# A change to a kernel

A Trainium2 kernel in Tile for eight cores. Each change is traced through the code before it is run; then its result is given, and at the end why.

## The inputs

From the reference program:

~~~python
kernel_name = 'mk_sandwich_d1_jaxref_r4_2a57c9'
_drawn_inputs = setup_float32
def setup_float32(seed: int=0):
    np.random.seed(seed)
    _w = jnp.asarray
    def _L0_attn_setup():
        import math
        import jax, jax.numpy as jnp
        import numpy as np
        NUM_HEAD = 16
        BLOCK_SIZE = 512
        def get_slopes(n):
            def pow2(n):
                start = 2 ** (-2 ** (-(math.log2(n) - 3)))
                return [start * start ** i for i in range(n)]
            if math.log2(n).is_integer():
                return pow2(n)
            c = 2 ** math.floor(math.log2(n))
            return pow2(c) + get_slopes(2 * c)[0::2][:n - c]
        key = jax.random.key(0)
        ks = jax.random.split(key, 5)
        B, T, C = (4, 512, 256)
        x = jax.random.normal(ks[0], (B, T, C), dtype=jnp.float32)
        Wq = 0.02 * jax.random.normal(ks[1], (C, C), dtype=jnp.float32)
        Wk = 0.02 * jax.random.normal(ks[2], (C, C), dtype=jnp.float32)
        Wv = 0.02 * jax.random.normal(ks[3], (C, C), dtype=jnp.float32)
        Wo = 0.02 * jax.random.normal(ks[4], (C, C), dtype=jnp.float32)
        return {'x': x, 'Wq': Wq, 'Wk': Wk, 'Wv': Wv, 'Wo': Wo}
    _L0_attn_in = _L0_attn_setup()
    def _L0_ffn_setup():
        import jax, jax.numpy as jnp
        import numpy as np
        B, S, H, I, E, TOP_K = (1, 512, 256, 512, 8, 2)
        key = jax.random.key(0)
        ks = jax.random.split(key, 6)
        x = jax.random.normal(ks[0], (B, S, H), dtype=jnp.float32)
        Wr = jax.random.normal(ks[1], (H, E), dtype=jnp.float32) * (1.0 / np.sqrt(H))
        br = jnp.zeros((E,), dtype=jnp.float32)
        W1 = jax.random.normal(ks[2], (E, H, I), dtype=jnp.float32) * (1.0 / np.sqrt(H))
        W3 = jax.random.normal(ks[3], (E, H, I), dtype=jnp.float32) * (1.0 / np.sqrt(H))
        W2 = jax.random.normal(ks[4], (E, I, H), dtype=jnp.float32) * (1.0 / np.sqrt(I))
        return {'x': x, 'Wr': Wr, 'br': br, 'W1': W1, 'W3': W3, 'W2': W2}
    _L0_ffn_in = _L0_ffn_setup()
    _d = {'L0_attn_x': _L0_attn_in['x'], 'L0_attn_Wq': _L0_attn_in['Wq'], 'L0_attn_Wk': _L0_attn_in['Wk'], 'L0_attn_Wv': _L0_attn_in['Wv'], 'L0_attn_Wo': _L0_attn_in['Wo'], 'L0_ffn_Wr': _L0_ffn_in['Wr'], 'L0_ffn_br': _L0_ffn_in['br'], 'L0_ffn_W1': _L0_ffn_in['W1'], 'L0_ffn_W3': _L0_ffn_in['W3'], 'L0_ffn_W2': _L0_ffn_in['W2']}
    _x0 = _d['L0_attn_x']
    _d['L0_attn_x'] = jax.random.normal(jax.random.fold_in(jax.random.key(0), 1), (1, 4096, 256), dtype=_x0.dtype)
    del _x0
    return _d
def setup_float32(seed=0):
    import zlib
    import numpy as np
    out = dict(_drawn_inputs(seed))
    spreads = {'L0_ffn_br': (0.0, 0.1)}
    factors = {}
    for name, (base, spread) in spreads.items():
        noise = np.random.default_rng([zlib.crc32(name.encode()), seed]).standard_normal(out[name].shape)
        drawn = base * np.exp(spread * noise) if base else spread * noise
        out[name] = jnp.asarray(drawn.astype(out[name].dtype))
    for name, factor in factors.items():
        out[name] = (out[name] * factor).astype(out[name].dtype)
    return out
def setup_inputs():
    return {k: jnp.asarray(v).astype(jnp.bfloat16) for k, v in setup_float32(0).items()}
~~~

## The kernel

This version passes the check below.

~~~python
import math
import ml_dtypes
import numpy as np
import concourse.bass as bass
from concourse import mybir
F32 = mybir.dt.float32
F16 = mybir.dt.float16
BF16 = mybir.dt.bfloat16
U32 = mybir.dt.uint32
ALU = mybir.AluOpType
ACTF = mybir.ActivationFunctionType
AX = mybir.AxisListType
NH, HD, T, C, E, I = 16, 16, 4096, 256, 8, 512
NQ = T // 8
SLOPES = [2.0 ** (-0.5 * (h + 1)) for h in range(NH)]
VS = 1.0 / 16.0
BMAX = 2.0
WIN = 2 * BMAX + 12.0
VG = 4 * 4 * (HD + 1)
VF = VG + 8
CF = C + 8
ORDER = (1, 3, 2, 0)
WAFTER = 6
BUDGET = 1
KR = 28
def input_shard_spec():
    return {}
def _pieces(v):
    out = []
    v = np.asarray(v, np.float64)
    for _ in range(3):
        p = v.astype(np.float32).astype(ml_dtypes.bfloat16)
        out.append(p)
        v = v - p.astype(np.float64)
    return out
def _tables():
    j = np.arange(T)
    jl = j % 64
    jh = j - jl
    kb = np.ones((12, T), ml_dtypes.bfloat16)
    for i in range(3):
        kb[3 + 2 * i] = jh
        kb[4 + 2 * i] = jl
    qb = np.zeros((4, 9, 4, NQ), ml_dtypes.bfloat16)
    t = np.arange(NQ)
    for g in range(4):
        for hq in range(4):
            s = SLOPES[4 * g + hq]
            for i, p in enumerate(_pieces(-s * 8 * t)):
                qb[hq, i, g] = p
            for i, p in enumerate(_pieces(s)):
                qb[hq, 3 + 2 * i, g] = p
                qb[hq, 4 + 2 * i, g] = p
    mask = np.zeros((8, 128, 128), ml_dtypes.bfloat16)
    sel = np.zeros((128, 16), ml_dtypes.bfloat16)
    p = np.arange(128)
    for hq in range(4):
        for u in range(16):
            sel[32 * hq + u, u] = 1
            for c in range(8):
                mask[c, 32 * hq + u] = np.where(p > 8 * u + c, -1e30, 0.0)
    cen = np.eye(C) - 1.0 / C
    blk = np.zeros((128, 32), ml_dtypes.bfloat16)
    for hq in range(4):
        blk[32 * hq : 32 * hq + 32, 8 * hq : 8 * hq + 8] = 1
    far = (np.arange(1024)[None, :] - 8 * p[:, None]).astype(np.float16)
    return kb, qb, mask, sel, cen.astype(ml_dtypes.bfloat16), blk, far
def _pieces_of(a, h, windowed):
    n = NQ
    if windowed:
        n = 16 + math.ceil(WIN / SLOPES[h] / 8)
    bins, cur, used = [], [], 0
    for kc in range(8 * a + 8):
        q0 = max(0, 16 * kc - 128 * a)
        q1 = min(128, 16 * kc + n - 128 * a)
        while q1 > q0:
            room = 512 - used
            if room == 0 or (kc >= 8 * a and q0 == 16 * kc - 128 * a and room < 16):
                bins.append((h, cur, used))
                cur, used = [], 0
                continue
            w = min(room, q1 - q0)
            cur.append((kc, q0, q0 + w, used))
            used += w
            q0 += w
    bins.append((h, cur, used))
    return bins
def _slots(a, windowed):
    slots, rest = [], []
    def width(todo, h):
        return (-len(todo[h]), -todo[h][0][2], h)
    for g in (3, 2, 1, 0):
        todo = {h: _pieces_of(a, h, windowed) for h in range(4 * g, 4 * g + 4)}
        used = []
        while True:
            left = sorted((h for h in todo if todo[h]), key=lambda h: width(todo, h))
            if len(left) < 2:
                break
            fresh = [h for h in left if h not in used]
            two = fresh[:2] if len(fresh) >= 2 else left[:2]
            slots.append([todo[h].pop(0) for h in two])
            used = two if len(fresh) >= 2 and not used else []
        for h in todo:
            rest += todo[h]
    while rest:
        one = rest.pop(0)
        other = next((o for o in rest if o[0] % 4 != one[0] % 4), None)
        if other is not None:
            rest.remove(other)
        slots.append([one] + ([other] if other else []))
    return slots
def _runs(starts):
    out, i = [], 0
    while i < len(starts):
        if i + 1 == len(starts):
            out.append((starts[i], 16, 1))
            break
        step, k = starts[i + 1] - starts[i], 2
        while i + k < len(starts) and starts[i + k] - starts[i + k - 1] == step:
            k += 1
        out.append((starts[i], step, k))
        i += k
    return out
def kernel(tc, ins, outs):
    nc = tc.nc
    x, wq, wk, wv, wo = (ins["L0_attn_" + n] for n in ("x", "Wq", "Wk", "Wv", "Wo"))
    wr, br, w1, w3, w2 = (ins["L0_ffn_" + n] for n in ("Wr", "br", "W1", "W3", "W2"))
    out = outs[0]
    groups = [list(range(8))]
    kb_np, qb_np, mask_np, sel_np, cen_np, blk_np, far_np = _tables()
    kb_d = nc.inline_tensor(kb_np, name="kbias")
    qb_d = nc.inline_tensor(qb_np, name="qbias")
    mask_d = nc.inline_tensor(mask_np, name="cmask")
    sel_d = nc.inline_tensor(sel_np, name="csel")
    cen_d = nc.inline_tensor(cen_np, name="ccen")
    blk_d = nc.inline_tensor(blk_np, name="cblk")
    far_d = nc.inline_tensor(far_np, name="cfar")
    idb_d = nc.inline_tensor(np.eye(128).astype(ml_dtypes.bfloat16), name="idb")
    id16_d = nc.inline_tensor(np.eye(128, dtype=np.float16), name="id16")
    id32_d = nc.inline_tensor(np.eye(128, dtype=np.float32), name="id32")
    iota_d = nc.inline_tensor(np.tile(np.arange(8, dtype=np.float32), (128, 1)), name="iota8")
    core_d = nc.inline_tensor(np.broadcast_to(np.arange(8, dtype=np.float32)[:, None, None], (8, 128, 1)).copy(), name="corec")
    pid = nc.sync.partition_id()
    from contextlib import ExitStack
    with ExitStack() as st:
        st.enter_context(tc.manual_schedule(engines={mybir.EngineType.PE, mybir.EngineType.Activation, mybir.EngineType.DVE}))
        cst = st.enter_context(tc.sbuf_pool(name="cst", bufs=1))
        wkp = st.enter_context(tc.sbuf_pool(name="wkp", bufs=3))
        pp = st.enter_context(tc.sbuf_pool(name="pp", bufs=6))
        early = ExitStack()
        stp = early.enter_context(tc.sbuf_pool(name="stp", bufs=1))
        sps = st.enter_context(tc.psum_pool(name="sps", bufs=2))
        ops = st.enter_context(tc.psum_pool(name="ops", bufs=1))
        gps = st.enter_context(tc.psum_pool(name="gps", bufs=2))
        def misc(shape, dt):
            return gps.tile(shape, dt, name="gu", tag="gu")
        xf = x[:, :, :].rearrange("o t d -> (o t) d")
        xk = stp.tile([128, 4, C], BF16, name="xk")
        xq = cst.tile([128, 4, C], BF16, name="xq")
        nc.sync.dma_start(
            out=xk[:], in_=xf.rearrange("(r i p) d -> r p i d", r=8, i=4)[bass.ds(pid, 1)].rearrange("o p i d -> (o p) i d")
        )
        wk_s = stp.tile([128, 2, C], BF16, name="wk_s")
        wv_s = stp.tile([128, 2, C], BF16, name="wv_s")
        wq_s = stp.tile([128, 2, C], BF16, name="wq_s")
        wo_s = cst.tile([128, 2, C], BF16, name="wo_s")
        cen = stp.tile([128, 2, C], BF16, name="cen")
        idb = cst.tile([128, 128], BF16, name="idbs")
        id16 = cst.tile([128, 128], F16, name="id16s")
        id32 = cst.tile([128, 128], F32, name="id32s")
        nc.scalar.dma_start(out=wk_s[:], in_=wk[:, :].rearrange("(k p) m -> p k m", p=128))
        nc.scalar.dma_start(out=cen[:], in_=cen_d[:, :].rearrange("(k p) m -> p k m", p=128))
        nc.scalar.dma_start(out=idb[:], in_=idb_d[:, :])
        nc.gpsimd.dma_start(out=wq_s[:], in_=wq[:, :].rearrange("(k p) m -> p k m", p=128))
        nc.gpsimd.dma_start(out=wv_s[:], in_=wv[:, :].rearrange("(k p) m -> p k m", p=128))
        nc.sync.dma_start(
            out=xq[:], in_=xf.rearrange("(a p r) d -> r p a d", a=4, p=128)[bass.ds(pid, 1)].rearrange("o p a d -> (o p) a d")
        )
        blk = stp.tile([128, 32], BF16, name="blk")
        warm = cst.tile([1, 8], F32, name="warm")
        nc.vector.memset(warm[:], 0.0)
        nc.scalar.activation(warm[:], warm[:], ACTF.Exp)
        kall = cst.tile([128, 4, T], BF16, name="kall")
        vall = cst.tile([128, 4, 8, VF], F16, name="vall")
        qb = stp.tile([128, 4, NQ], BF16, name="qb")
        mhalf = cst.tile([128, 8], F32, name="mhalf")
        nc.gpsimd.memset(mhalf[:], -0.5)
        nc.gpsimd.memset(qb[:], 0.0)
        for hq in range(4):
            nc.sync.dma_start(out=kall[32 * hq + 16 : 32 * hq + 28, 3, :], in_=kb_d[:, :])
        for hq in range(4):
            nc.sync.dma_start(out=qb[32 * hq + 16 : 32 * hq + 25, :, :], in_=qb_d[hq])
        sel = cst.tile([128, 16], BF16, name="sel")
        nc.sync.dma_start(out=sel[:], in_=sel_d[:, :])
        mask = cst.tile([128, 128], BF16, name="mask")
        nc.sync.dma_start(out=mask[:], in_=mask_d[bass.ds(pid, 1), :, :].rearrange("o p u -> (o p) u"))
        core = cst.tile([128, 1], F32, name="core")
        nc.sync.dma_start(out=core[:], in_=core_d[bass.ds(pid, 1), :, :].rearrange("o p u -> (o p) u"))
        nc.sync.dma_start(out=blk[:], in_=blk_d[:, :])
        for g in (2, 1, 0):
            for hq in range(4):
                nc.sync.dma_start(out=kall[32 * hq + 16 : 32 * hq + 28, g, :], in_=kb_d[:, :])
        nc.sync.dma_start(out=wo_s[:], in_=wo[:, :].rearrange("(k p) m -> p k m", p=128))
        nc.sync.dma_start(out=id32[:], in_=id32_d[:, :])
        nc.sync.dma_start(out=id16[:], in_=id16_d[:, :])
        iota8 = cst.tile([128, 8], F32, name="iota8s")
        nc.sync.dma_start(out=iota8[:], in_=iota_d[:, :])
        wr_s = cst.tile([128, 2, E], BF16, name="wr_s")
        nc.sync.dma_start(out=wr_s[:], in_=wr[:, :].rearrange("(k p) m -> p k m", p=128))
        br_s = cst.tile([128, E], BF16, name="br_s")
        nc.sync.dma_start(out=br_s[:], in_=br.rearrange("(o e) -> o e", o=1).to_broadcast([128, E]))
        w1_s = cst.tile([128, E, 2, I], BF16, name="w1_s")
        w3_s = cst.tile([128, E, 2, I], BF16, name="w3_s")
        w2_s = cst.tile([128, E, 4, C], BF16, name="w2_s")
        one16 = cst.tile([1, 512], F16, name="one16")
        ones1 = cst.tile([128, 1], F16, name="ones1")
        wkp_s = stp.tile([128, 2, NH, 32], F16, name="wkp_s")
        wqp_s = stp.tile([128, 2, NH, 32], F16, name="wqp_s")
        wvp_s = stp.tile([128, 2, C], F16, name="wvp_s")
        nc.vector.memset(wkp_s[:], 0.0)
        nc.vector.memset(wqp_s[:], 0.0)
        nc.vector.memset(one16[:], 0.0)
        nc.vector.memset(ones1[:], 1.0)
        vloc = stp.tile([128, 4, VF], F16, name="vloc")
        nc.gpsimd.memset(vloc[:], 1.0)
        vl4 = vloc[:, :, 0:VG].rearrange("p g (i h d) -> p g i h d", i=4, h=4)
        va = vall[:, :, :, 0:VG].rearrange("p g r (i h d) -> p g r i h d", i=4, h=4)
        def centred(w, dst, padded):
            ps = sps.tile([128, 2, 512], F32, name="sp", tag="sp")
            for mb in range(2):
                for k in range(2):
                    nc.tensor.matmul(ps[:, mb, 0:C], lhsT=cen[:, k, 128 * mb : 128 * mb + 128], rhs=w[:, k, :], start=k == 0, stop=k == 1)
            if padded:
                nc.scalar.mul(dst[:, :, :, 0:HD], ps[:, :, 0:C].rearrange("p k (h d) -> p k h d", h=NH), 16.0)
            else:
                nc.scalar.mul(dst[:], ps[:, :, 0:C], 16.0)
        def rstd(mv, eps, name, n=1):
            ve = wkp.tile([128, n], F32, name="ve", tag="ve")
            nc.vector.tensor_scalar_add(ve[:], mv[:, :, 1], eps)
            r = wkp.tile([128, n], F32, name="rs", tag="rs")
            nc.gpsimd.tensor_tensor(r[:], ve[:], mhalf[:, 0:n], ALU.pow)
            return r
        def turn(xt, name):
            xT = stp.tile([128, 2, NQ], BF16, name="xT" + name)
            for k in range(2):
                tp = misc([128, NQ], BF16)
                for i in range(4):
                    nc.tensor.transpose(tp[:, 128 * i : 128 * i + 128], xt[:, i, 128 * k : 128 * k + 128], idb[:])
                nc.scalar.copy(xT[:, k, :], tp[:])
            return xT
        def stats(xt, mv):
            s6 = wkp.tile([128, 4, 6], F32, name="s64", tag="s64")
            for i in range(4):
                nc.vector.bn_stats(s6[:, i, :], xt[:, i, :])
            for i in range(4):
                nc.vector.bn_aggr(mv[:, i, :], s6[:, i, :])
        def halves(r, name):
            hl = wkp.tile([128, 2, 4], BF16, name="hl" + name)
            nc.vector.tensor_copy(hl[:, 0, :], r[:])
            nc.vector.tensor_tensor(hl[:, 1, :], r[:], hl[:, 0, :], ALU.subtract)
            return hl
        def along(hl, rb):
            for i in range(4):
                for u in range(2):
                    nc.tensor.matmul(
                        rb[:, 128 * i : 128 * i + 128], lhsT=hl[:, u, i : i + 1].to_broadcast([128, 128]), rhs=idb[:],
                        start=u == 0, stop=u == 1,
                    )
        def proj_mm(w, xT, g, ps):
            for k in range(2):
                nc.tensor.matmul(ps, lhsT=w[:, k, 4 * g : 4 * g + 4, :], rhs=xT[:, k, :], start=k == 0, stop=k == 1)
        def scale(dst, ps, sc, rb):
            nc.vector.scalar_tensor_tensor(dst, ps, sc, rb[:], ALU.mult, ALU.mult)
        def norm2(sq, g, ps):
            nc.tensor.matmul(ps[32 * g : 32 * g + 32, :], lhsT=blk[:], rhs=sq[:], start=True, stop=True, tile_position=(0, 32 * g))
        kloc = stp.tile([128, 4, NQ], BF16, name="kloc")
        qraw = stp.tile([128, 4, NQ], BF16, name="qraw")
        qh = cst.tile([128, 4, NQ], BF16, name="qh")
        mvk = wkp.tile([128, 4, 2], F32, name="mvk")
        mvq = wkp.tile([128, 4, 2], F32, name="mvq")
        heat = misc([128, 512], F32)
        for _ in range(4):
            nc.tensor.matmul(
                heat[:], lhsT=wkp_s[:, 0, 0:4, :], rhs=wkp_s[:, 0].rearrange("p h r -> p (h r)"), start=True, stop=True
            )
        centred(wk_s, wkp_s, True)
        xkT = turn(xk, "k")
        stats(xk, mvk)
        rk = rstd(mvk, 1e-5, "k", 4)
        k3 = ops.tile([128, NQ], F32, name="k3ps", tag="o")
        proj_mm(wkp_s, xkT, 3, k3[:])
        centred(wq_s, wqp_s, True)
        k3s = stp.tile([128, NQ], F32, name="raw", tag="raw")
        nc.scalar.copy(k3s[:], k3[:])
        xqT = turn(xq, "q")
        stats(xq, mvq)
        ka = sps.tile([128, 2, 512], F32, name="sp", tag="sp")
        proj_mm(wkp_s, xkT, 2, ka[:, 0, :])
        hlk = halves(rk, "k")
        rv = wkp.tile([128, 4], F32, name="rv")
        nc.vector.tensor_scalar_mul(rv[:], rk[:], VS / 16)
        rbk = ops.tile([128, NQ], F32, name="rbk", tag="y")
        along(hlk, rbk)
        rq = rstd(mvq, 1e-5, "q", 4)
        scale(kloc[:, 3, :], k3s[:], 1 / 16, rbk)
        centred(wv_s, wvp_s, False)
        q3 = ops.tile([128, NQ], F32, name="q3ps", tag="o")
        proj_mm(wqp_s, xqT, 3, q3[:])
        hlq = halves(rq, "q")
        q3s = stp.tile([128, NQ], F32, name="raw", tag="raw")
        nc.scalar.copy(q3s[:], q3[:])
        rbq = misc([128, NQ], F32)
        along(hlq, rbq)
        rbks = stp.tile([128, NQ], F32, name="rbks")
        nc.scalar.copy(rbks[:], rbk[:])
        proj_mm(wkp_s, xkT, 1, ka[:, 1, :])
        scale(qraw[:, 3, :], q3s[:], 1 / 64, rbq)
        nc.vector.tensor_tensor(qh[:, 3, :], qraw[:, 3, :], qb[:, 3, :], ALU.add)
        scale(kloc[:, 2, :], ka[:, 0, :], 1 / 16, rbks)
        vps = []
        for i2 in range(2):
            if i2 == 0:
                ps = misc([128, 2, C], F32)[:]
            else:
                ps = sps.tile([128, 2, 512], F32, name="sp", tag="sp")[:, 0, :].rearrange("p (b c) -> p b c", b=2)
            for b in range(2):
                for k in range(2):
                    nc.tensor.matmul(
                        ps[:, b, :], lhsT=xkT[:, k, 128 * (2 * i2 + b) : 128 * (2 * i2 + b) + 128], rhs=wvp_s[:, k, :],
                        start=k == 0, stop=k == 1,
                    )
            vps.append(ps)
        rbqs = stp.tile([128, NQ], F32, name="rbqs")
        for i in range(4):
            src = vps[i // 2][:, i % 2, :].rearrange("p (g h d) -> p g h d", g=4, h=4)
            nc.scalar.mul(vl4[:, :, i, :, 0:HD], src, rv[:, i : i + 1])
        nc.scalar.copy(rbqs[:], rbq[:])
        k0 = ops.tile([128, NQ], F32, name="k0ps", tag="o")
        proj_mm(wkp_s, xkT, 0, k0[:])
        q2 = ops.tile([128, NQ], F32, name="q2ps", tag="y")
        proj_mm(wqp_s, xqT, 2, q2[:])
        q1 = misc([128, NQ], F32)
        proj_mm(wqp_s, xqT, 1, q1[:])
        q0 = misc([128, NQ], F32)
        proj_mm(wqp_s, xqT, 0, q0[:])
        scale(kloc[:, 1, :], ka[:, 1, :], 1 / 16, rbks)
        scale(kloc[:, 0, :], k0[:], 1 / 16, rbks)
        for g, ps in ((2, q2), (1, q1), (0, q0)):
            scale(qraw[:, g, :], ps[:], 1 / 64, rbqs)
            nc.vector.tensor_tensor(qh[:, g, :], qraw[:, g, :], qb[:, g, :], ALU.add)
        def largest(src, eng, ps):
            sqs = []
            for g in (3, 2, 1, 0):
                sq = stp.tile([128, NQ], BF16, name="sq", tag="sq", bufs=4)
                eng.tensor_tensor(sq[:], src[:, g, :], src[:, g, :], ALU.mult)
                sqs.append((g, sq))
            for g, sq in sqs:
                yield None
                norm2(sq, g, ps)
            mx = wkp.tile([128, 1], F32, name="n2mx")
            nc.vector.reduce_max(mx[:], ps[:], axis=AX.X)
            yield mx
        def key_norms():
            for kmx in largest(kloc, nc.vector, ops.tile([128, NQ], F32, name="nk", tag="y")):
                yield
            nc.vector.tensor_scalar_min(vloc[:, 0, VG : VG + 1], kmx[:], 60000.0)
        steps = [(a, slot) for a in ORDER for slot in _slots(a, True)]
        sc, ex = {}, {}
        def open_o():
            o_ps = ops.tile([128, 4, 128], F32, name="o_ps", tag="o")
            nc.tensor.matmul(o_ps[:].rearrange("p g q -> p (g q)"), lhsT=one16[0:1, 0:128], rhs=one16[:], start=True, stop=False, skip_group_check=True)
            return o_ps
        def scores(a, slots):
            outs, work = [], []
            for i, slot in enumerate(slots):
                s_ps = sps.tile([128, 2, 512], F32, name="sp", tag="sp")
                mine = []
                for b, (h, cur, used) in enumerate(slot):
                    for n, (kc, q0, q1, off) in enumerate(cur):
                        mine.append((n, b, 32 * (h % 4), h // 4, kc, q0, q1, off))
                outs.append((s_ps, mine))
                work += [(w[0], i, w[1], w[2:], s_ps) for w in mine]
            for n, i, b, (r, g, kc, q0, q1, off), s_ps in sorted(work, key=lambda w: w[:3]):
                nc.tensor.matmul(
                    s_ps[:, b, off : off + q1 - q0],
                    lhsT=kall[r : r + KR, g, 128 * kc : 128 * kc + 128],
                    rhs=qh[r : r + KR, g, 128 * a + q0 : 128 * a + q1],
                    start=n == 0, stop=False, skip_group_check=True,
                )
            late = []
            for i, slot in enumerate(slots):
                for b, (h, cur, used) in enumerate(slot):
                    runs = _runs([off for kc, q0, _, off in cur if q0 == 16 * kc - 128 * a])
                    late += [(n, i, b, 32 * (h % 4), run) for n, run in enumerate(runs)]
            for n, i, b, r, (s0, step, cnt) in sorted(late):
                v = outs[i][0][:, b, s0 : s0 + 16]
                m = sel[r : r + 32, :]
                if cnt > 1:
                    v = bass.AP(v.tensor, v.offset, [list(v.ap[0]), [step, cnt], [1, 16]])
                    m = m.unsqueeze(1).to_broadcast([32, cnt, 16])
                nc.tensor.matmul(v, lhsT=mask[r : r + 32, :], rhs=m, start=False, stop=False, skip_group_check=True)
            return outs
        def expo(slot, s_ps):
            p_sb = pp.tile([128, 2, 512], F16, name="p_sb", tag="p")
            useds = [bn[2] for bn in slot]
            lo = min(useds)
            first = nc.scalar.activation(p_sb[:, 0 : len(slot), 0:lo], s_ps[:, 0 : len(slot), 0:lo], ACTF.Exp)
            for b, u in enumerate(useds):
                if u > lo:
                    nc.scalar.activation(p_sb[:, b, lo:u], s_ps[:, b, lo:u], ACTF.Exp)
            return p_sb, first
        def weigh(o_ps, todo):
            jobs = sorted(((w[0], i, w[1], w, p_sb) for i, (work, p_sb) in enumerate(todo) for w in work), key=lambda j: j[:3])
            jobs = [j[3:] for j in jobs]
            for (n, b, r, g, kc, q0, q1, off), p_sb in jobs:
                nc.tensor.matmul(
                    o_ps[r : r + HD + 1, g, q0:q1],
                    lhsT=va[:, g, kc // 4, kc % 4, r // 32, :],
                    rhs=p_sb[:, b, off : off + q1 - q0],
                    start=False, stop=False, skip_group_check=True, tile_position=(0, r),
                )
        flag = cst.tile([128, 1], F32, name="flag")
        def check_bound():
            for qmx in largest(qraw, nc.gpsimd, misc([128, NQ], F32)):
                yield
            kmx = wkp.tile([128, 1], F32, name="kmxa")
            nc.vector.reduce_max(kmx[:], vall[:, 0, :, VG : VG + 1].rearrange("p r o -> p (r o)"), axis=AX.X)
            nc.vector.tensor_tensor(qmx[:], qmx[:], kmx[:], ALU.mult)
            over = wkp.tile([128, 1], F16, name="over")
            nc.vector.tensor_scalar(over[:], qmx[:], BMAX * BMAX * 0.97, None, ALU.is_gt)
            for _ in range(3):
                yield
            fl = misc([128, 1], F32)
            nc.tensor.matmul(fl[:], lhsT=over[:].to_broadcast([128, 128]), rhs=ones1[:], start=True, stop=True)
            nc.vector.tensor_copy(flag[:], fl[:])
            early.close()
            late = st.enter_context(tc.sbuf_pool(name="late", bufs=1))
            hold["first"] = late.tile([128, 8, CF], BF16, name="first")
            hold["gath"] = late.tile([128, 3, 8, C], BF16, name="gath")
        def load_experts(after):
            first = None
            for e in range(E):
                for d, w, k in ((w1_s, w1, "(k p) i -> p k i"), (w3_s, w3, "(k p) i -> p k i"), (w2_s, w2, "(k p) i -> p k i")):
                    one = nc.sync.dma_start(out=d[:, e], in_=w[e, :, :].rearrange(k, p=128))
                    if first is None:
                        first = one
                        tc.add_manual_dep(
                            one.ins, after.ins.name,
                            mybir.DependencyInfo(mybir.DependencyClass.Sync, mybir.DependencyReason.DATA),
                            reason="the expert weights follow the keys and values",
                        )
        x1s, x2ts, cws = {}, {}, {}
        hold = {}
        def row_max(a):
            far = wkp.tile([128, 1024], F16, name="far", bufs=1)
            nc.sync.dma_start(out=far[:], in_=far_d[:, :])
            farm = wkp.tile([128, 1024], BF16, name="farm", bufs=1)
            nc.vector.tensor_scalar(farm[:], far[:], core[:], -1e30, ALU.is_gt, ALU.mult)
            m = wkp.tile([128, NH], F32, name="rmx")
            for h in range(NH):
                r, g = 32 * (h % 4), h // 4
                mj = wkp.tile([128, 8], F32, name="mj")
                for j in range(a + 1):
                    ps = sps.tile([128, 2, 512], F32, name="sp", tag="sp")
                    for b in range(2):
                        k0 = 1024 * j + 512 * b
                        nc.tensor.matmul(
                            ps[:, b, :], lhsT=qh[r : r + KR, g, 128 * a : 128 * a + 128], rhs=kall[r : r + KR, g, k0 : k0 + 512],
                            start=True, stop=True,
                        )
                    for b in range(2):
                        pf = ps[:, b, :]
                        if j == a:
                            sm = wkp.tile([128, 512], F32, name="smk", bufs=1)
                            nc.vector.tensor_tensor(sm[:], pf, farm[:, 512 * b : 512 * b + 512], ALU.add)
                            pf = sm[:]
                        nc.vector.reduce_max(mj[:, 2 * j + b : 2 * j + b + 1], pf, axis=AX.X)
                nc.vector.reduce_max(m[:, h : h + 1], mj[:, 0 : 2 * a + 2], axis=AX.X)
            mp = wkp.tile([128, NH, 32], BF16, name="mp")
            nc.vector.memset(mp[:], 0.0)
            nc.vector.tensor_scalar_mul(m[:], m[:], -1.0)
            for i in range(3):
                nc.vector.tensor_copy(mp[:, :, 25 + i], m[:])
                if i < 2:
                    nc.vector.tensor_tensor(m[:], m[:], mp[:, :, 25 + i], ALU.subtract)
            tp = misc([128, 4, 128], BF16)
            for g in range(4):
                nc.tensor.transpose(tp[:, g, :], mp[:, 4 * g : 4 * g + 4, :].rearrange("p h r -> p (h r)"), idb[:])
            nc.vector.tensor_tensor(qh[:, :, 128 * a : 128 * a + 128], qh[:, :, 128 * a : 128 * a + 128], tp[:], ALU.add)
        def post(a, o_ps):
            o_sb = wkp.tile([128, 4, 128], F32, name="o_sb", bufs=2)
            nc.vector.tensor_copy(o_sb[:], o_ps[:])
            yield
            yield
            t_ps = misc([128, 4, 128], F32)
            for g in range(4):
                nc.tensor.transpose(t_ps[:, g, :], o_sb[:, g, :], id32[:])
            tv = t_ps[:].rearrange("p g (h r) -> p (g h) r", h=4)
            rl = wkp.tile([128, NH, 1], F32, name="rl")
            nc.vector.reciprocal(rl[:], tv[:, :, HD : HD + 1])
            on = wkp.tile([128, NH, HD], F16, name="on")
            nc.vector.tensor_tensor(on[:], tv[:, :, 0:HD], rl[:].to_broadcast([128, NH, HD]), ALU.mult)
            for _ in range(2):
                yield
            t2 = misc([128, 2, 128], F16)
            onf = on[:].rearrange("p h d -> p (h d)")
            for k in range(2):
                nc.tensor.transpose(t2[:, k, :], onf[:, 128 * k : 128 * k + 128], id16[:])
            onT = wkp.tile([128, 2, 128], F16, name="onT")
            nc.vector.tensor_copy(onT[:], t2[:])
            yield
            a_ps = misc([128, C], F32)
            for k in range(2):
                nc.tensor.matmul(a_ps[:], lhsT=onT[:, k, :], rhs=wo_s[:, k, :], start=k == 0, stop=k == 1)
            at = wkp.tile([128, C], F32, name="at", bufs=1)
            nc.scalar.copy(at[:], a_ps[:])
            s6 = wkp.tile([128, 6], F32, name="s6", tag="s6")
            nc.vector.bn_stats(s6[:], at[:])
            mv = wkp.tile([128, 1, 2], F32, name="mvp")
            nc.vector.bn_aggr(mv[:, 0, :], s6[:])
            r = rstd(mv, 1e-5 * VS * VS, "a")
            yield
            yield
            x1 = wkp.tile([128, C], F32, name="x1", bufs=4)
            nc.vector.tensor_scalar(x1[:], at[:], mv[:, 0, 0:1], r[:], ALU.subtract, ALU.mult)
            nc.vector.tensor_tensor(x1[:], x1[:], xq[:, a, :], ALU.add)
            x1s[a] = x1
            s6 = wkp.tile([128, 6], F32, name="s6", tag="s6")
            nc.vector.bn_stats(s6[:], x1[:])
            mv = wkp.tile([128, 1, 2], F32, name="mvp")
            nc.vector.bn_aggr(mv[:, 0, :], s6[:])
            r = rstd(mv, 1e-5, "b")
            yield
            yield
            xh = wkp.tile([128, C], F16, name="xh2", bufs=2)
            nc.vector.tensor_scalar(xh[:], x1[:], mv[:, 0, 0:1], r[:], ALU.subtract, ALU.mult)
            yield
            t3 = misc([128, 2, 128], F16)
            for k in range(2):
                nc.tensor.transpose(t3[:, k, :], xh[:, 128 * k : 128 * k + 128], id16[:])
            x2t = wkp.tile([128, 2, 128], F16, name="x2t")
            nc.vector.tensor_copy(x2t[:], t3[:])
            x2ts[a] = x2t
            ready.extend((a, e, half) for e in range(E) for half in range(2))
            yield
            l_ps = misc([128, E], F32)
            for k in range(2):
                nc.tensor.matmul(l_ps[:], lhsT=x2t[:, k, :], rhs=wr_s[:, k, :], start=k == 0, stop=k == 1)
            lg = wkp.tile([128, E], F32, name="lg")
            nc.vector.tensor_tensor(lg[:], l_ps[:], br_s[:], ALU.add)
            mx = wkp.tile([128, 8], F32, name="mx")
            ix = wkp.tile([128, 8], U32, name="ix")
            nc.vector.max(mx[:], lg[:])
            nc.vector.max_index(ix[:], mx[:], lg[:])
            ixf = wkp.tile([128, 2], F32, name="ixf")
            nc.vector.tensor_copy(ixf[:], ix[:, 0:2])
            th = wkp.tile([128, 1], F32, name="th")
            df = wkp.tile([128, 1], F32, name="df")
            nc.vector.tensor_tensor(df[:], mx[:, 0:1], mx[:, 1:2], ALU.subtract)
            yield
            nc.scalar.activation(th[:], df[:], ACTF.Tanh, scale=0.5)
            yield
            wgt = wkp.tile([128, 2], F32, name="wgt")
            nc.vector.tensor_scalar(wgt[:, 0:1], th[:], 0.5, 0.5, ALU.mult, ALU.add)
            nc.vector.tensor_scalar(wgt[:, 1:2], th[:], -0.5, 0.5, ALU.mult, ALU.add)
            c1 = wkp.tile([128, E], F32, name="c1")
            nc.vector.tensor_scalar(c1[:], iota8[:], ixf[:, 0:1], wgt[:, 0:1], ALU.is_equal, ALU.mult)
            c2 = wkp.tile([128, E], F32, name="c2")
            nc.vector.tensor_scalar(c2[:], iota8[:], ixf[:, 1:2], wgt[:, 1:2], ALU.is_equal, ALU.mult)
            cw = wkp.tile([128, E], F32, name="cw")
            nc.vector.tensor_tensor(cw[:], c1[:], c2[:], ALU.add)
            cws[a] = cw
        pipe = {"h": None, "y": []}
        ys, accs = {}, {}
        def gate_up(a, e, half, wide):
            gu = (sps.tile([128, 2, 2, 128], F32, name="sp", tag="sp") if wide else misc([128, 2, 2, 128], F32))
            src = x2ts[a]
            for v, w in ((0, w1_s), (1, w3_s)):
                for j in range(2):
                    ic = 2 * half + j
                    for k in range(2):
                        nc.tensor.matmul(gu[:, v, j, :], lhsT=w[:, e, k, 128 * ic : 128 * ic + 128], rhs=src[:, k, :], start=k == 0, stop=k == 1)
            return gu
        def gating(gu, late):
            th = wkp.tile([128, 2, 128], F32, name="tht")
            hh = wkp.tile([128, 2, 128], BF16, name="hht", bufs=4)
            if late:
                nc.scalar.activation(th[:], gu[:, 0], ACTF.Silu)
                nc.vector.scalar_tensor_tensor(hh[:], th[:], 2.0, gu[:, 1], ALU.mult, ALU.mult)
                return hh
            nc.scalar.activation(th[:], gu[:, 0], ACTF.Tanh, scale=0.5)
            gg = wkp.tile([128, 2, 128], F32, name="ggt")
            nc.vector.scalar_tensor_tensor(gg[:], th[:], 1.0, gu[:, 0], ALU.add, ALU.mult)
            nc.vector.tensor_tensor(hh[:], gg[:], gu[:, 1], ALU.mult)
            return hh
        def second(a, e, half, hh, late):
            if half == 0:
                ys[a] = ops.tile([128, C], F32, name="y_ps", tag="o" if late and e % 2 else "y")
            for j in range(2):
                ic = 2 * half + j
                nc.tensor.matmul(ys[a][:], lhsT=hh[:, j, :], rhs=w2_s[:, e, ic, :], start=ic == 0, stop=ic == 3)
            if half == 0:
                return
            while a not in cws:
                beside(1)
            c = cws[a][:, e : e + 1]
            if e == 0:
                accs[a] = wkp.tile([128, C], F32, name="acc", bufs=2)
                nc.scalar.mul(accs[a][:], ys[a][:], c)
            elif late and not posts:
                nc.vector.scalar_tensor_tensor(accs[a][:], ys[a][:], c, accs[a][:], ALU.mult, ALU.add)
            else:
                yc = wkp.tile([128, C], F32, name="yc", bufs=2)
                nc.scalar.mul(yc[:], ys[a][:], c)
                nc.gpsimd.tensor_tensor(accs[a][:], accs[a][:], yc[:], ALU.add)
            if e == E - 1:
                dones.append(done(a, accs[a]))
                background()
        def unit(u, wide=False, late=False):
            gate(late)
            if len(pipe["y"]) > (2 if u is not None else 0):
                one, hh = pipe["y"].pop(0)
                second(*one, hh, late)
            pipe["h"] = (u, gate_up(*u, wide)) if u is not None else None
        def gate(late=False):
            h, pipe["h"] = pipe["h"], None
            if h is not None:
                pipe["y"].append((h[0], gating(h[1], late)))
        def drain(late=False):
            while pipe["h"] is not None or pipe["y"]:
                unit(None, late=late)
            while dones:
                background()
        def done(a, yt):
            yield
            s6 = wkp.tile([128, 6], F32, name="s6", tag="s6")
            nc.vector.bn_stats(s6[:], yt[:])
            mv = wkp.tile([128, 1, 2], F32, name="mvp")
            nc.vector.bn_aggr(mv[:, 0, :], s6[:])
            r = rstd(mv, 4e-5, "c")
            nc.vector.tensor_scalar_sub(yt[:], yt[:], mv[:, 0, 0:1])
            yield
            yield
            ob = wkp.tile([128, CF], BF16, name="ob")
            nc.vector.scalar_tensor_tensor(ob[:, 0:C], yt[:], r[:], x1s[a][:], ALU.mult, ALU.add)
            if a == ORDER[0]:
                nc.vector.tensor_copy(ob[:, C:CF], flag[:].to_broadcast([128, CF - C]))
            obs[a] = ob
        dones = []
        def background():
            for gen in list(dones):
                if next(gen, "end") == "end":
                    dones.remove(gen)
        obs = {}
        def send(a):
            n = CF if a == ORDER[0] else C
            to = hold["first" if a == ORDER[0] else "gath"]
            to = to[:] if a == ORDER[0] else to[:, ORDER.index(a) - 1]
            with tc.collective(replica_groups=groups, shared_outs=[to], sems=1) as cc:
                (rs,) = cc.sems
                inc = cc.remote_dma_broadcast_einops(to, obs[a][:, 0:n], remote_sem=rs, repeat="R p f -> S p R f")
                cc.wait_inc(rs, inc, acquire=[to])
            nc.sync.dma_start(out=out[:, :, :].rearrange("o (a p r) d -> a p (o r) d", a=4, p=128)[a], in_=to[:, :, 0:C])
        order = ORDER
        last = {a: max(n for n, st_ in enumerate(steps) if st_[0] == a) for a in order}
        ready, posts, sent = [], [], []
        o_of, pend = {}, []
        def beside(count):
            for _ in range(count):
                if posts:
                    pa, gen = posts[0]
                    if next(gen, "end") == "end":
                        posts.pop(0)
                background()
            for d in list(obs):
                if d not in sent and not posts:
                    send(d)
                    sent.append(d)
        def fill(n):
            if ready and n >= 0:
                unit(ready.pop(0))
        def exp_of(n):
            if n < len(steps) and n not in ex:
                ex[n] = expo(steps[n][1], sc[n][0])
        def score(ns):
            ns = [n for n in ns if n < len(steps) and n not in sc]
            tiles = sorted({steps[n][0] for n in ns}, key=order.index)
            for a in tiles:
                mine = [n for n in ns if steps[n][0] == a]
                for n, o in zip(mine, scores(a, [steps[n][1] for n in mine])):
                    sc[n] = o
        def turn_of(n):
            a = steps[n][0]
            two = bool(ready) and n + 1 <= last[a]
            took = [n, n + 1] if two else [n]
            for m in took:
                exp_of(m)
            gate()
            score([took[-1] + 1, took[-1] + 2] if two else [n + 1, n + 2])
            if not two:
                exp_of(n + 1)
            if n == WAFTER:
                load_experts(ex[n][1])
            if a not in o_of:
                o_of[a] = open_o()
            pend.extend((sc[m][1], ex[m][0]) for m in took)
            if len(pend) >= 2 or took[-1] == last[a]:
                weigh(o_of[a], pend)
                pend.clear()
            if took[-1] == last[a]:
                posts.append((a, post(a, o_of[a])))
            for m in took:
                if n >= 4:
                    beside(1)
                if two:
                    gate()
                    exp_of(m + 2)
                fill(m)
            return took[-1] + 1
        kslots = kall[:].rearrange("p g (r t) -> p g r t", r=8)
        kparts = {(g, hq): kslots[32 * hq : 32 * hq + 16, g] for g in range(4) for hq in range(4)}
        with tc.collective(
            replica_groups=groups, shared_outs=[*kparts.values(), *(vall[:, g] for g in range(4))], sems=8
        ) as cc:
            tot = {}
            def send_k(g):
                tot[g] = 0
                for hq in range(4):
                    tot[g] += cc.remote_dma_broadcast_einops(
                        kparts[g, hq], kloc[32 * hq : 32 * hq + 16, g], remote_sem=cc.sems[g], repeat="R p t -> S p R t"
                    )
            def send_v(g):
                tot[4 + g] = cc.remote_dma_broadcast_einops(
                    vall[:, g], vloc[:, g], remote_sem=cc.sems[4 + g], repeat="R p f -> S p R f"
                )
            def wait_k(g):
                cc.wait_inc(cc.sems[g], tot[g], acquire=[kparts[g, hq] for hq in range(4)])
            def wait_v(g):
                cc.wait_inc(cc.sems[4 + g], tot[4 + g], acquire=[vall[:, g]])
            send_k(3)
            send_v(3)
            send_k(2)
            wait_k(3)
            for n in (0, 1):
                sc[n] = scores(steps[n][0], [steps[n][1]])[0]
            ex[0] = expo(steps[0][1], sc[0][0])
            send_k(1)
            send_v(2)
            wait_k(2)
            wait_v(3)
            send_k(0)
            send_v(1)
            norms = key_norms()
            n = 0
            while n < 5:
                n = turn_of(n)
                next(norms, None)
            for _ in norms:
                pass
            wait_v(2)
            send_v(0)
            for g in (1, 0):
                wait_k(g)
                wait_v(g)
        dones.append(check_bound())
        while n < len(steps):
            n = turn_of(n)
        wide = False
        while posts or ready:
            late = True
            beside(1)
            for _ in range(1):
                if ready:
                    wide = not wide
                    unit(ready.pop(0), wide, late)
        drain(True)
        for d in obs:
            if d not in sent:
                send(d)
        anyf = wkp.tile([1, 1], F32, name="anyf")
        nc.vector.reduce_max(anyf[:], hold["first"][0:1, :, C], axis=AX.X)
        anyi = cst.tile([1, 1], mybir.dt.int32, name="anyi")
        nc.vector.tensor_copy(anyi[:], anyf[:])
        redo = nc.values_load(anyi[0:1, 0:1], min_val=0, max_val=128)
        with tc.If(redo > 0):
            cws.clear()
            for a in range(4):
                row_max(a)
                o_ps = open_o()
                for slot in _slots(a, False):
                    s_ps, work = scores(a, [slot])[0]
                    weigh(o_ps, [(work, expo(slot, s_ps)[0])])
                for _ in post(a, o_ps):
                    pass
                ready.clear()
                for e in range(E):
                    for half in range(2):
                        unit((a, e, half))
                drain()
                send(a)
~~~

## The check

Each version is built for the chip and then run in the instruction-level simulator with its race detector on. The run must end, and the outputs must be finite and agree with the reference within bounds. A version can fail by a data race, a semaphore race, a deadlock, NaN or inf, wrong values, a read of memory that it has not written, or a refusal by the build. The simulator fills memory that was never written with NaN and refuses most reads of bytes that still belong to an earlier tile. Tile gives a tile its slot at its first write; tiles of one tag take their slots in the order in which the code first writes them, while other ready work may be reordered; a deadlock over slots is found when the kernel is built.

## Change 1, to the kernel above

~~~diff
--- before.py
+++ after.py
@@ -86,28 +86,38 @@
     bins.append((h, cur, used))
     return bins
 def _slots(a, windowed):
-    slots, rest = [], []
-    def width(todo, h):
-        return (-len(todo[h]), -todo[h][0][2], h)
-    for g in (3, 2, 1, 0):
-        todo = {h: _pieces_of(a, h, windowed) for h in range(4 * g, 4 * g + 4)}
+    slots, rest = [], {r: [] for r in range(4)}
+    def pair(todo):
         used = []
         while True:
-            left = sorted((h for h in todo if todo[h]), key=lambda h: width(todo, h))
+            left = sorted((r for r in todo if todo[r]), key=lambda r: (-len(todo[r]), r))
             if len(left) < 2:
                 break
-            fresh = [h for h in left if h not in used]
+            fresh = [r for r in left if r not in used]
             two = fresh[:2] if len(fresh) >= 2 else left[:2]
-            slots.append([todo[h].pop(0) for h in two])
+            slots.append([todo[r].pop(0) for r in two])
             used = two if len(fresh) >= 2 and not used else []
-        for h in todo:
-            rest += todo[h]
-    while rest:
-        one = rest.pop(0)
-        other = next((o for o in rest if o[0] % 4 != one[0] % 4), None)
-        if other is not None:
-            rest.remove(other)
-        slots.append([one] + ([other] if other else []))
+    for g in (3, 2, 1, 0):
+        todo = {r: [] for r in range(4)}
+        for r in range(4):
+            for h, cur, used in _pieces_of(a, 4 * g + r, windowed):
+                (todo if used >= 480 else rest)[r].append(([(h, cur)], used))
+        pair(todo)
+        for r in range(4):
+            rest[r] += todo[r]
+    for r in range(4):
+        banks = []
+        for heads, used in sorted(rest[r], key=lambda b: -b[1]):
+            k = next((k for k in range(len(banks)) if banks[k][1] + used <= 512), None)
+            if k is None:
+                banks.append((heads, used))
+            else:
+                more, off = banks[k]
+                more = more + [(h, [(kc, q0, q1, o + off) for kc, q0, q1, o in cur]) for h, cur in heads]
+                banks[k] = (more, off + used)
+        rest[r] = banks
+    pair(rest)
+    slots += [[one] for r in range(4) for one in rest[r]]
     return slots
 def _runs(starts):
     out, i = [], 0
@@ -368,16 +378,20 @@
         sc, ex = {}, {}
         def open_o():
             o_ps = ops.tile([128, 4, 128], F32, name="o_ps", tag="o")
+            hold["o"] += 1
             nc.tensor.matmul(o_ps[:].rearrange("p g q -> p (g q)"), lhsT=one16[0:1, 0:128], rhs=one16[:], start=True, stop=False, skip_group_check=True)
             return o_ps
         def scores(a, slots):
-            outs, work = [], []
+            outs, work, late = [], [], []
             for i, slot in enumerate(slots):
                 s_ps = sps.tile([128, 2, 512], F32, name="sp", tag="sp")
                 mine = []
-                for b, (h, cur, used) in enumerate(slot):
-                    for n, (kc, q0, q1, off) in enumerate(cur):
-                        mine.append((n, b, 32 * (h % 4), h // 4, kc, q0, q1, off))
+                for b, (heads, used) in enumerate(slot):
+                    for h, cur in heads:
+                        for kc, q0, q1, off in cur:
+                            mine.append((sum(w[1] == b for w in mine), b, 32 * (h % 4), h // 4, kc, q0, q1, off))
+                        runs = _runs([off for kc, q0, _, off in cur if q0 == 16 * kc - 128 * a])
+                        late += [(sum(w[2] == b and w[1] == i for w in late), i, b, 32 * (h % 4), run) for run in runs]
                 outs.append((s_ps, mine))
                 work += [(w[0], i, w[1], w[2:], s_ps) for w in mine]
             for n, i, b, (r, g, kc, q0, q1, off), s_ps in sorted(work, key=lambda w: w[:3]):
@@ -387,12 +401,7 @@
                     rhs=qh[r : r + KR, g, 128 * a + q0 : 128 * a + q1],
                     start=n == 0, stop=False, skip_group_check=True,
                 )
-            late = []
-            for i, slot in enumerate(slots):
-                for b, (h, cur, used) in enumerate(slot):
-                    runs = _runs([off for kc, q0, _, off in cur if q0 == 16 * kc - 128 * a])
-                    late += [(n, i, b, 32 * (h % 4), run) for n, run in enumerate(runs)]
-            for n, i, b, r, (s0, step, cnt) in sorted(late):
+            for n, i, b, r, (s0, step, cnt) in sorted(late, key=lambda w: w[:3]):
                 v = outs[i][0][:, b, s0 : s0 + 16]
                 m = sel[r : r + 32, :]
                 if cnt > 1:
@@ -402,7 +411,7 @@
             return outs
         def expo(slot, s_ps):
             p_sb = pp.tile([128, 2, 512], F16, name="p_sb", tag="p")
-            useds = [bn[2] for bn in slot]
+            useds = [used for _, used in slot]
             lo = min(useds)
             first = nc.scalar.activation(p_sb[:, 0 : len(slot), 0:lo], s_ps[:, 0 : len(slot), 0:lo], ACTF.Exp)
             for b, u in enumerate(useds):
@@ -450,7 +459,7 @@
                             reason="the expert weights follow the keys and values",
                         )
         x1s, x2ts, cws = {}, {}, {}
-        hold = {}
+        hold = {"o": 0}
         def row_max(a):
             far = wkp.tile([128, 1024], F16, name="far", bufs=1)
             nc.sync.dma_start(out=far[:], in_=far_d[:, :])
@@ -490,6 +499,7 @@
         def post(a, o_ps):
             o_sb = wkp.tile([128, 4, 128], F32, name="o_sb", bufs=2)
             nc.vector.tensor_copy(o_sb[:], o_ps[:])
+            hold["o"] -= 1
             yield
             yield
             t_ps = misc([128, 4, 128], F32)
@@ -595,7 +605,7 @@
             return hh
         def second(a, e, half, hh, late):
             if half == 0:
-                ys[a] = ops.tile([128, C], F32, name="y_ps", tag="o" if late and e % 2 else "y")
+                ys[a] = ops.tile([128, C], F32, name="y_ps", tag="o" if late and not hold["o"] and e % 2 else "y")
             for j in range(2):
                 ic = 2 * half + j
                 nc.tensor.matmul(ys[a][:], lhsT=hh[:, j, :], rhs=w2_s[:, e, ic, :], start=ic == 0, stop=ic == 3)
@@ -667,10 +677,9 @@
         o_of, pend = {}, []
         def beside(count):
             for _ in range(count):
-                if posts:
-                    pa, gen = posts[0]
-                    if next(gen, "end") == "end":
-                        posts.pop(0)
+                for one in list(posts):
+                    if next(one[1], "end") == "end":
+                        posts.remove(one)
                 background()
             for d in list(obs):
                 if d not in sent and not posts:
~~~

### Trace

1. Hunks in order.
   - `_slots`: pieces with `used >= 480` pair within a group. The smaller ones go to `rest[r]` and are packed, several heads per bank, by row group r = h % 4.
   - `open_o` adds 1 to `hold["o"]`.
   - `scores` walks `(heads, used)` entries and builds `late` in the same loop; PSUM tag "sp".
   - The `late` sort gains a key.
   - `expo` unpacks `used`.
   - `hold` starts as `{"o": 0}`.
   - `post` subtracts 1 after its copy.
   - `second` takes tag "o" only when `not hold["o"]`.
   - `beside` advances every post instead of the first.

2. Packing a bank. Can two heads overlap, or leave a gap that Exp reads? Each bin is contiguous from 0 to `used`. A merge shifts each `o` by `off` and sets `off + used`, bounded by 512. At a=0, r=2 the sizes are 282, 170, 64, 48. 282+170=452; 64 would make 516, so it opens a second bank; 48 makes 500. No gap and no overlap, and each 16-wide diagonal start stays inside its bin.

3. Row tiles. The Trainium skill's PSUM page says two row tiles writing one bank at once collide. Does merging heads mix row tiles? `rest` is keyed by r, and `pair` takes two different r, one per bank. The mask matmul uses `mask[r : r + 32, :]` with the same r. Each bank has one row tile throughout.

4. Accumulate flags. `start=n==0` clears the whole bank, so exactly one matmul per bank may carry it, and first. The count `sum(w[1] == b for w in mine)` runs over all heads of the bank and gives 0, 1, 2 and so on. Sorting by (n, i, b) puts 0 first. A later head finds its columns' bits clear and overwrites. In `late`, the comprehension is evaluated before `+=`, so runs of one head share n. The key `w[:3]` only orders them, and all carry `start=False`. Closed.

5. `weigh` unpacks `(n, b, r, g, kc, q0, q1, off)`, the same eight fields, and takes g from the head itself. A bank holding several g lands in different columns of `o_ps`. `expo` handles either order of widths, since it takes `min` and then each `u > lo`.

6. Do the first steps read keys or values that have not arrived? For a=1:
   - Heads 13 to 15 total 1600 each: 512, 512, 512, 64. Head 12 gives 512, 504, 448.
   - Group 3 has 2, 3, 3, 3 large banks, so five slots, 0 to 4, with one r=3 bank left over.
   - Group 2: head 8 is 496, heads 9 and 10 give one 512 each, head 11 two. That is two slots, 5 and 6.
   - The banks from `rest` begin at slot 7.

   Before `wait_k(3)` nothing is scored; slots 0 and 1 are group 3. In `while n < 5`, `ready` is empty, so turns are single. The turn n=4 scores up to 6, which is group 2, after `wait_k(2)`. `weigh` there reaches slot 3 only, group 3, after `wait_v(3)`. Turn 5 scores 7 after the remaining waits. It fits.

7. `WAFTER` is 6. a=1's leftovers form 2, 2, 2 and 4 banks, so four pairs and two singles: 13 slots, last 12. Turn 6 is reached singly, so `load_experts` runs. `check_bound` starts at turn 5, holds its "gu" tile over its calls 2 to 5 (turns 6 to 9), and ends with its ninth call at turn 13. `post(1)` starts at turn 12 and first takes a "gu" tile in its call 3. No meeting, and `flag` and `hold["first"]` precede any `done(1)`.

8. `beside` now interleaves posts. How far apart are two of them? A post takes 14 calls. Tiles 3 and 2 have more steps than that, so the close pair is post(2) and post(0). For a=0:
   - Group 3 gives four 512 banks (two slots).
   - Group 2 gives 480, 502 and 512 (one slot, one over).
   - Leftovers are 2, 1, 2, 3 banks (four slots).

   That is seven steps. With one `beside` per step, post(2) leads post(0) by about 7 or 8 calls.

9. Single-buffered `at` is written in call 6 and last read in call 8. Would post(0) write it before post(2) reads it? That needs a lead of 1. At 7 or 8, post(2) is at call 13 or later when post(0) reaches call 6. `o_sb` (two buffers) is held over calls 1 to 3. `mvp` and `rs` (three buffers) are held from call 6 to 10, not overlapping at this lead; one `done` may hold another. `x2t` and `cw` have three slots for four tiles, but tile 1's sixteen units run during tiles 3 and 2, so theirs are free before tile 0 needs them.

10. "gu" has two slots. Calls 3, 5, 6, 11 and 12 use one each. At a lead of 7, call 5 of post(0) and call 12 of post(2) fall in one `beside`; at 8, calls 3 and 11. A gate-up tile X may be held then. Does the third tile wait on X, whose reader comes later? Post(2)'s tile is written and read completely before its yield (`lg` from `l_ps`, or `x2t` from `t3`), so its slot is free when post(0)'s tile is first written. The allocator takes slots from a free pool, so X's slot is not needed. This is the tightest point.

11. Tag "o", one slot. `open_o` for the next tile follows the previous post's first call, made in the same turn by `beside(1)`. Post(0)'s copy likewise happens in its last turn, so `hold["o"]` is 0 in the final loop and y tiles may use "o". In the redo, `open_o` and `post` balance, and `drain()` is not late.

12. The loop `while a not in cws: beside(1)` ends, because every post advances. It runs after `gate`, so no gate-up tile is held. `posts.remove(one)` iterates over a copy. Sends still require `not posts`, and the final `for d in obs` covers the rest.

13. Weighing: bank packing, flags, arrival order and tag lifetimes all close. The riskiest new access is the third "gu" tile when two posts share one `beside`; the complete read of post(2)'s tile inside its own segment closes it. The forecast is a pass.

Verdict before the run: it passes the check (chance of passing: 85 in 100).

### Result

The version passed the check.

## Why change 1 passed

A near version deadlocked:

~~~text
concourse.bass_interp.DeadlockException: Deadlock detected!
Tile y_ps_3166 (needed by I-3167, InstMatmult from kernel.py::618) is waiting for a slot of tag 'o' of pool 'ops' (bufs=1); all of that tag's slots are held by o_ps_2730.
If the tiles on a line above must be live at the same time, raise bufs= for their tag or give some of them another tag.
Core 0, ins I-3168, InstMatmult from kernel.py::618 deadlocked waiting for instruction I-3167, InstMatmult from kernel.py::618 to start in instruction I-3168
Core 0, ins I-3170, InstMatmult from kernel.py::599 deadlocked waiting for instruction I-3168, InstMatmult from kernel.py::618 to start in instruction I-3170
[cut]
~~~

From that version to this one (the hunks that bear on the fault; 2 others are left out):

~~~diff
--- before.py
+++ after.py
@@ -384,31 +379,28 @@
         def open_o():
             o_ps = ops.tile([128, 4, 128], F32, name="o_ps", tag="o")
+            hold["o"] += 1
             nc.tensor.matmul(o_ps[:].rearrange("p g q -> p (g q)"), lhsT=one16[0:1, 0:128], rhs=one16[:], start=True, stop=False, skip_group_check=True)
             return o_ps
         def scores(a, slots):
-            outs, work = [], []
+            outs, work, late = [], [], []
             for i, slot in enumerate(slots):
                 s_ps = sps.tile([128, 2, 512], F32, name="sp", tag="sp")
                 mine = []
                 for b, (heads, used) in enumerate(slot):
-                    for m, (h, cur) in enumerate(heads):
-                        for n, (kc, q0, q1, off) in enumerate(cur):
-                            mine.append((n, b, 32 * (h % 4), h // 4, kc, q0, q1, off, m == 0 and n == 0))
+                    for h, cur in heads:
+                        for kc, q0, q1, off in cur:
+                            mine.append((sum(w[1] == b for w in mine), b, 32 * (h % 4), h // 4, kc, q0, q1, off))
+                        runs = _runs([off for kc, q0, _, off in cur if q0 == 16 * kc - 128 * a])
+                        late += [(sum(w[2] == b and w[1] == i for w in late), i, b, 32 * (h % 4), run) for run in runs]
                 outs.append((s_ps, mine))
                 work += [(w[0], i, w[1], w[2:], s_ps) for w in mine]
-            for n, i, b, (r, g, kc, q0, q1, off, fresh), s_ps in sorted(work, key=lambda w: w[:3]):
+            for n, i, b, (r, g, kc, q0, q1, off), s_ps in sorted(work, key=lambda w: w[:3]):
                 nc.tensor.matmul(
                     s_ps[:, b, off : off + q1 - q0],
                     lhsT=kall[r : r + KR, g, 128 * kc : 128 * kc + 128],
                     rhs=qh[r : r + KR, g, 128 * a + q0 : 128 * a + q1],
-                    start=fresh, stop=False, skip_group_check=True,
+                    start=n == 0, stop=False, skip_group_check=True,
                 )
-            late = []
-            for i, slot in enumerate(slots):
-                for b, (heads, used) in enumerate(slot):
-                    for h, cur in heads:
-                        runs = _runs([off for kc, q0, _, off in cur if q0 == 16 * kc - 128 * a])
-                        late += [(n, i, b, 32 * (h % 4), run) for n, run in enumerate(runs)]
-            for n, i, b, r, (s0, step, cnt) in sorted(late):
+            for n, i, b, r, (s0, step, cnt) in sorted(late, key=lambda w: w[:3]):
                 v = outs[i][0][:, b, s0 : s0 + 16]
                 m = sel[r : r + 32, :]
@@ -468,5 +460,5 @@
                         )
         x1s, x2ts, cws = {}, {}, {}
-        hold = {}
+        hold = {"o": 0}
         def row_max(a):
             far = wkp.tile([128, 1024], F16, name="far", bufs=1)
@@ -508,4 +500,5 @@
             o_sb = wkp.tile([128, 4, 128], F32, name="o_sb", bufs=2)
             nc.vector.tensor_copy(o_sb[:], o_ps[:])
+            hold["o"] -= 1
             yield
             yield
@@ -613,5 +606,5 @@
         def second(a, e, half, hh, late):
             if half == 0:
-                ys[a] = ops.tile([128, C], F32, name="y_ps", tag="o" if late and e % 2 else "y")
+                ys[a] = ops.tile([128, C], F32, name="y_ps", tag="o" if late and not hold["o"] and e % 2 else "y")
             for j in range(2):
                 ic = 2 * half + j
@@ -685,8 +678,7 @@
         def beside(count):
             for _ in range(count):
-                if posts:
-                    pa, gen = posts[0]
-                    if next(gen, "end") == "end":
-                        posts.pop(0)
+                for one in list(posts):
+                    if next(one[1], "end") == "end":
+                        posts.remove(one)
                 background()
             for d in list(obs):
~~~

The easiest place to break is the single slot of tag "o" in pool `ops`. `open_o` puts a tile's `o_ps` there, and that tile is released only after `nc.vector.tensor_copy(o_sb[:], o_ps[:])`, the first call of `post`. In the final loop a late odd expert may ask for the same slot as `y_ps`.

The near version's message names exactly this: `y_ps_3166` waits for a slot of tag 'o' (bufs=1) held by `o_ps_2730`. Its `beside` advanced only `posts[0]`. Likely post(2) was still unfinished at the head of the list, so post(0)'s copy had not been written when a late odd `second` asked for "o". PE, Activation and DVE are each scheduled in code order here (`manual_schedule`), so the copy came too late. The message names the two tiles but not the stalled post.

Two changes close it. `for one in list(posts):` advances every post, and `turn_of` appends the post before its `beside(1)`, so the copy is written in the same turn. `tag="o" if late and not hold["o"] and e % 2 else "y"` takes "o" only once every opened `o_ps` has had its copy written. By the code's count the first already makes `hold["o"]` 0 before the final loop. No run separates the two. The one-slot rule comes from the message.

On a chip. No chip run of this version is shown, and a pass in the simulator leaves that open.

The trace in hindsight. The forecast was right. Step 11 decided it: the new post's copy falls in the turn that appends it, so "o" is free for late y tiles. It did not say that the old `beside`, once the packing shortens tile 0, could leave that copy unwritten behind an unfinished post. Step 10 called the "gu" slots "the tightest point"; the near run shows "o" as the place that really broke.

Recounted and correct: 14 calls of `post`, nine of `check_bound`, 13 slots for a=1, seven for a=0, and the 282, 170, 64, 48 packing. Step 8's "about 7 or 8" assumes how the turns pair up, which was not worked out; at a lead of 6 step 9's `at` argument still holds. The pass settles the "gu" and buffer doubts.

To carry over. When a change shortens a loop or lets a second consumer borrow a one-slot tag, check that the instruction releasing the earlier tile is already written, in code order, before the borrower's first write. A queue that advances only its head can hold that release back.
